# Splitting the fused activation helpers of the gate/up stage on the Scalar and Vector engines into separate steps, and reordering the calls in the prologue and the hardware loop

A Trainium2 kernel in raw Bass, reviewed for correctness before it was run.

## The reference

~~~python
import numpy as np
import jax
import jax.numpy as jnp
def _softmax(x, axis=-1):
    return jax.nn.softmax(x, axis=axis)
def _gelu(x):
    return jax.nn.gelu(x, approximate=True)
def _silu(x):
    return jax.nn.silu(x)
def _sigmoid(x):
    return jax.nn.sigmoid(x)
def _layernorm(x, axis=-1, eps=1e-05):
    m = jnp.mean(x, axis=axis, keepdims=True)
    v = jnp.var(x, axis=axis, keepdims=True)
    return (x - m) / jnp.sqrt(v + eps)
def _scatter_add(tgt, idx, src, axis=0):
    return tgt.at[idx].add(src)
def _segment_sum(src, seg, n):
    return jax.ops.segment_sum(src, seg, n)
kernel_name = 'mk_cond_resid_d4_seqx_r8_5b4a4c'
def setup_inputs(seed: int=0):
    np.random.seed(seed)
    _w = jnp.asarray
    def _rec_inputs():
        import jax
        import jax.numpy as jnp
        _rk = jax.random.key(seed)
        x = -7.109e-05 + 0.9999 * jax.random.normal(jax.random.fold_in(_rk, 1), (8, 128, 512), jnp.float32)
        _lenS = 128 - jax.random.randint(jax.random.fold_in(_rk, 7), (8,), 0, max(1, 128 // 4) + 1, jnp.int32)
        _lenS2 = 128 - jax.random.randint(jax.random.fold_in(_rk, 8), (8,), 0, max(1, 128 // 4) + 1, jnp.int32)
        itok_B_0_15 = jax.random.randint(jax.random.fold_in(_rk, 11), (8,), 0, 16, jnp.int32)
        itok_B_0_7 = jax.random.randint(jax.random.fold_in(_rk, 12), (8,), 0, 8, jnp.int32)
        itok_B_0_4 = jax.random.randint(jax.random.fold_in(_rk, 13), (8,), 0, 5, jnp.int32)
        itok_B_2_6 = jax.random.randint(jax.random.fold_in(_rk, 14), (8,), 2, 7, jnp.int32)
        return (x, itok_B_0_15, itok_B_0_7, itok_B_0_4, itok_B_2_6)
    x, itok_B_0_15, itok_B_0_7, itok_B_0_4, itok_B_2_6 = _rec_inputs()
    def _L0_cond_setup():
        import jax, jax.numpy as jnp
        import numpy as np
        MAX_LORAS = 16
        IN, OUT = (512, 512)
        B, S = (8, 256)
        key = jax.random.key(seed)
        k1, k2, k3 = jax.random.split(key, 3)
        x = jax.random.normal(k1, (B, S, IN), dtype=jnp.float32)
        adapter_ids = jax.random.randint(k2, (B,), 0, MAX_LORAS)
        weight = jax.random.normal(k3, (MAX_LORAS, OUT, IN), dtype=jnp.float32) * 0.02
        return {'x': x, 'adapter_ids': adapter_ids, 'weight': weight}
    _L0_cond_all = _L0_cond_setup()
    _L0_cond_in = {k: v for k, v in _L0_cond_all.items() if k in ('weight',)}
    del _L0_cond_all
    def _L1_cond_setup():
        import jax, jax.numpy as jnp
        import numpy as np
        TOP_K = 2
        LANG_BIAS = 5.0
        SCALING = 32.0 / 16.0
        LANGUAGE_PAD_ID = -1
        key = jax.random.key(seed)
        ks = jax.random.split(key, 6)
        B, T, D, O, E, R = (4, 256, 512, 512, 8, 16)
        x = jax.random.normal(ks[0], (B, T, D), dtype=jnp.float32)
        language_ids = jax.random.randint(ks[1], (B,), 0, E).astype(jnp.int64)
        W = jax.random.normal(ks[2], (O, D), dtype=jnp.float32) * (1.0 / np.sqrt(D))
        Wr = jax.random.normal(ks[3], (E, D), dtype=jnp.float32) * (1.0 / np.sqrt(D))
        A = jax.random.normal(ks[4], (E, R, D), dtype=jnp.float32) * (1.0 / np.sqrt(D))
        Bm = jax.random.normal(ks[5], (O, R), dtype=jnp.float32) * 0.0
        Bm = jnp.broadcast_to(Bm, (E, O, R)) + jax.random.normal(ks[5], (E, O, R), dtype=jnp.float32) * 0.02
        return {'x': x, 'language_ids': language_ids, 'W': W, 'Wr': Wr, 'A': A, 'B': Bm}
    _L1_cond_all = _L1_cond_setup()
    _L1_cond_in = {k: v for k, v in _L1_cond_all.items() if k in ('W', 'Wr', 'A', 'B')}
    del _L1_cond_all
    def _L2_cond_setup():
        import jax, jax.numpy as jnp
        import numpy as np
        B, S, D_IN, D_OUT = (8, 256, 512, 512)
        R, NUM_LABELERS = (32, 5)
        LORA_SCALING = 16 / 32
        key = jax.random.key(seed)
        k1, k2, k3, k4, k5, k6 = jax.random.split(key, 6)
        inp = {'input': jax.random.normal(k1, (B, S, D_IN), dtype=jnp.float32), 'weight': jax.random.normal(k2, (D_OUT, D_IN), dtype=jnp.float32) * 0.02, 'bias': jax.random.normal(k3, (D_OUT,), dtype=jnp.float32) * 0.02, 'lora_A': jax.random.normal(k4, (NUM_LABELERS, D_IN, R), dtype=jnp.float32) * 0.02, 'lora_B': jax.random.normal(k5, (D_OUT, R), dtype=jnp.float32) * 0.02, 'labeler_index': jax.random.randint(k6, (B,), 0, NUM_LABELERS, dtype=jnp.int64) if jax.config.jax_enable_x64 else jax.random.randint(k6, (B,), 0, NUM_LABELERS, dtype=jnp.int32)}
        return inp
    _L2_cond_all = _L2_cond_setup()
    _L2_cond_in = {k: v for k, v in _L2_cond_all.items() if k in ('weight', 'bias', 'lora_A', 'lora_B')}
    del _L2_cond_all
    def _L3_cond_setup():
        import jax, jax.numpy as jnp
        import numpy as np
        B, N, H, F = (4, 64, 512, 1376)
        L, R, RANK = (1, 16, 16)
        SCALE = 0.5
        key = jax.random.key(seed)
        ks = jax.random.split(key, 12)
        nrm = lambda k, shape, fan: jax.random.normal(k, shape, jnp.float32) * fan ** (-0.5)
        inp = {'x': jax.random.normal(ks[0], (B, N, H), jnp.float32), 'W_gate': nrm(ks[1], (F, H), H), 'W_up': nrm(ks[2], (F, H), H), 'W_down': nrm(ks[3], (H, F), F), 'A_gate': nrm(ks[4], (L, R, RANK, H), H), 'B_gate': nrm(ks[5], (L, R, F, RANK), RANK), 'A_up': nrm(ks[6], (L, R, RANK, H), H), 'B_up': nrm(ks[7], (L, R, F, RANK), RANK), 'A_down': nrm(ks[8], (L, R, RANK, F), F), 'B_down': nrm(ks[9], (L, R, H, RANK), RANK), 'lora_indices': jax.random.randint(ks[10], (B,), 0, R), 'layer_idx': 0}
        return inp
    _L3_cond_all = _L3_cond_setup()
    _L3_cond_in = {k: v for k, v in _L3_cond_all.items() if k in ('W_gate', 'W_up', 'W_down', 'A_gate', 'B_gate', 'A_up', 'B_up', 'A_down', 'B_down')}
    del _L3_cond_all
    return {'x': x, 'itok_B_0_15': itok_B_0_15, 'itok_B_0_7': itok_B_0_7, 'itok_B_0_4': itok_B_0_4, 'itok_B_2_6': itok_B_2_6, 'L0_cond_weight': _L0_cond_in['weight'], 'L1_cond_W': _L1_cond_in['W'], 'L1_cond_Wr': _L1_cond_in['Wr'], 'L1_cond_A': _L1_cond_in['A'], 'L1_cond_B': _L1_cond_in['B'], 'L2_cond_weight': _L2_cond_in['weight'], 'L2_cond_bias': _L2_cond_in['bias'], 'L2_cond_lora_A': _L2_cond_in['lora_A'], 'L2_cond_lora_B': _L2_cond_in['lora_B'], 'L3_cond_W_gate': _L3_cond_in['W_gate'], 'L3_cond_W_up': _L3_cond_in['W_up'], 'L3_cond_W_down': _L3_cond_in['W_down'], 'L3_cond_A_gate': _L3_cond_in['A_gate'], 'L3_cond_B_gate': _L3_cond_in['B_gate'], 'L3_cond_A_up': _L3_cond_in['A_up'], 'L3_cond_B_up': _L3_cond_in['B_up'], 'L3_cond_A_down': _L3_cond_in['A_down'], 'L3_cond_B_down': _L3_cond_in['B_down']}
def reference(x, itok_B_0_15, itok_B_0_7, itok_B_0_4, itok_B_2_6, L0_cond_weight, L1_cond_W, L1_cond_Wr, L1_cond_A, L1_cond_B, L2_cond_weight, L2_cond_bias, L2_cond_lora_A, L2_cond_lora_B, L3_cond_W_gate, L3_cond_W_up, L3_cond_W_down, L3_cond_A_gate, L3_cond_B_gate, L3_cond_A_up, L3_cond_B_up, L3_cond_A_down, L3_cond_B_down):
    import jax
    import jax.numpy as jnp
    def _L0_cond_ref(x, adapter_ids, weight):
        import jax, jax.numpy as jnp
        import numpy as np
        MAX_LORAS = 16
        IN, OUT = (512, 512)
        B, S = (8, 256)
        w = weight[adapter_ids]
        return jnp.einsum('bsi,boi->bso', x, w)
    def _L1_cond_ref(x, language_ids, W, Wr, A, B):
        import jax, jax.numpy as jnp
        import numpy as np
        TOP_K = 2
        LANG_BIAS = 5.0
        SCALING = 32.0 / 16.0
        LANGUAGE_PAD_ID = -1
        base = jnp.einsum('btd,od->bto', x, W)
        E = Wr.shape[0]
        logits = jnp.einsum('btd,ed->bte', x.astype(jnp.float32), Wr.astype(jnp.float32))
        expert_targets = language_ids
        valid = expert_targets >= 0
        tgt = jnp.where(valid, expert_targets, 0)
        bias = jax.nn.one_hot(tgt, E, dtype=logits.dtype) * LANG_BIAS
        bias = jnp.where(valid[:, None], bias, 0.0)
        logits = logits + bias[:, None, :]
        topw, topi = jax.lax.top_k(logits, TOP_K)
        weights = jax.nn.softmax(topw, axis=-1)
        gates = jnp.sum(jax.nn.one_hot(topi, E, dtype=weights.dtype) * weights[..., None], axis=-2)
        gates = gates.astype(x.dtype)
        h = jnp.einsum('btd,erd->bter', x, A)
        lora_out = jnp.einsum('bter,bte,eor->bto', h, gates, B)
        return base + SCALING * lora_out
    def _L2_cond_ref(input, weight, bias, lora_A, lora_B, labeler_index):
        import jax, jax.numpy as jnp
        import numpy as np
        B, S, D_IN, D_OUT = (8, 256, 512, 512)
        R, NUM_LABELERS = (32, 5)
        LORA_SCALING = 16 / 32
        base = jnp.einsum('bsi,oi->bso', input, weight) + bias
        labelers_A = lora_A[labeler_index]
        ax = jnp.einsum('bsi,bir->bsr', input, labelers_A)
        delta = jnp.einsum('bsr,or->bso', ax, lora_B)
        return base + delta * LORA_SCALING
    def _L3_cond_ref(x, W_gate, W_up, W_down, A_gate, B_gate, A_up, B_up, A_down, B_down, lora_indices, layer_idx):
        import jax, jax.numpy as jnp
        import numpy as np
        B, N, H, F = (4, 64, 512, 1376)
        L, R, RANK = (1, 16, 16)
        SCALE = 0.5
        def lora_add(base, inp, A, B):
            Ab = A[layer_idx][lora_indices]
            Bb = B[layer_idx][lora_indices]
            t = jnp.einsum('bri,bni->bnr', Ab, inp)
            return base + jnp.einsum('bor,bnr->bno', Bb, t) * SCALE
        gate = lora_add(jnp.einsum('bnh,fh->bnf', x, W_gate), x, A_gate, B_gate)
        up = lora_add(jnp.einsum('bnh,fh->bnf', x, W_up), x, A_up, B_up)
        act = jax.nn.silu(gate) * up
        down = lora_add(jnp.einsum('bnf,hf->bnh', act, W_down), act, A_down, B_down)
        return down
    x = x + _L0_cond_ref(x, itok_B_0_15, L0_cond_weight)
    x = x + _L1_cond_ref(x, itok_B_0_7, L1_cond_W, L1_cond_Wr, L1_cond_A, L1_cond_B)
    x = x + _L2_cond_ref(x, L2_cond_weight, L2_cond_bias, L2_cond_lora_A, L2_cond_lora_B, itok_B_0_4)
    x = x + _L3_cond_ref(x, L3_cond_W_gate, L3_cond_W_up, L3_cond_W_down, L3_cond_A_gate, L3_cond_B_gate, L3_cond_A_up, L3_cond_B_up, L3_cond_A_down, L3_cond_B_down, itok_B_2_6, 0)
    return x
_drawn_inputs = setup_inputs
def setup_inputs(seed=0):
    import zlib
    import numpy as np
    out = dict(_drawn_inputs(seed))
    spreads = {}
    factors = {'L1_cond_Wr': 3.28, 'L2_cond_bias': 3.813}
    for name, (base, spread) in spreads.items():
        noise = np.random.default_rng([zlib.crc32(name.encode()), seed]).standard_normal(out[name].shape)
        drawn = base * np.exp(spread * noise) if base else spread * noise
        out[name] = jnp.asarray(drawn.astype(out[name].dtype))
    for name, factor in factors.items():
        out[name] = (out[name] * factor).astype(out[name].dtype)
    return out
~~~

## The kernel before

This version passed the check below.

Parts that the change does not touch are left out, as marked.

~~~python
from contextlib import ExitStack
import concourse.bass as bass
from concourse import mybir
F32 = mybir.dt.float32
F32R = mybir.dt.float32r
I32 = mybir.dt.int32
U32 = mybir.dt.uint32
ALU = mybir.AluOpType
ACT = mybir.ActivationFunctionType
AX_X = mybir.AxisListType.X
P = 128
B, S, D = 8, 128, 512
C = D // P
T = B * S
H = 2
HB = B // H
HT = T // H
E, R = 8, 16
ER = E * R
TM1 = ER + E
R2 = 32
RG = 2 * R
FC = 11
LANG_BIAS = 5.0
SCALING1 = 2.0
SCALING = 0.5
BANK = 512
KC = C - 1
WARM_UP = 9
W0_RING = 3
def bass_four_residual_layers(nc, xT, ids0, ids1, ids2, ids3, w0, w1, aw1, b1, w2, a2, b2, bias2,
                              wgu, agu, sel, bgu, wd, ad, bd, out):
    ctx = ExitStack()
    with ctx:
# ... lines 35 to 37 left out
        KB = 1024
# ... lines 39 to 80 left out
        act_hl = at("act_hl", o_act, [FC, 2, T], F32R)
        act_f = [at(f"act_f{i}", o_slot2 + i * 2 * KB, [HT]) for i in range(2)]
        ad_raw = at("ad_raw", o_act + 80 * KB, [B, FC, R])
        ad_hl = at("ad_hl", o_ad, [B, FC, 2, R], F32R)
        td_st = at("td_st", o_slot2 + 4 * KB, [T], F32R)
        td_uv = [at(f"td_uv{i}", o_slot2 + 2 * i * KB, [HT], F32R) for i in range(H)]
        bd_raw = at("bd_raw", o_raw, [B // 2, D])
        bd_st = at("bd_st", o_bst, [B // 2, D], F32R)
# ... lines 89 to 122 left out
        bank = [ctx.enter_context(nc.psum_tensor(f"bank{i}", [P, BANK], F32)) for i in range(8)]
        def sem(name):
            return ctx.enter_context(nc.semaphore(name))
# ... lines 126 to 144 left out
        main_done = sem("main_done")
        gate_done, up_done = sem("gate_done"), sem("up_done")
        td_tm, td_done, down_done = sem("td_tm"), sem("td_done"), sem("down_done")
        w0_hi, y0_copied, x1_hi = sem("w0_hi"), sem("y0_copied"), sem("x1_hi")
        w12_hi, gap_exp, hg_hi = sem("w12_hi"), sem("gap_exp"), sem("hg_hi")
        x_hi, t2_hi, t3_uv_hi, t3_hi = sem("x_hi"), sem("t2_hi"), sem("t3_uv_hi"), sem("t3_hi")
        sel_copied, t2_uv_hi, td_uv_hi = sem("sel_copied"), sem("t2_uv_hi"), sem("td_uv_hi")
        wgu_hi, bgu_hi, silu_done, act_hi = sem("wgu_hi"), sem("bgu_hi"), sem("silu_done"), sem("act_hi")
        ad_hi, down_hi, td_hi = sem("ad_hi"), sem("down_hi"), sem("td_hi")
        w0_lo, x1_sum, x1_lo = sem("w0_lo"), sem("x1_sum"), sem("x1_lo")
# ... lines 155 to 159 left out
        t2_uv_lo, td_uv_lo, hi_lo_copied = sem("t2_uv_lo"), sem("td_uv_lo"), sem("hi_lo_copied")
        wgu_lo, bgu_ready, act_mul, act_lo = sem("wgu_lo"), sem("bgu_ready"), sem("act_mul"), sem("act_lo")
        ad_lo, down_lo, td_lo, x3_sum = sem("ad_lo"), sem("down_lo"), sem("td_lo"), sem("x3_sum")
        def w0_landed(b):
# ... lines 164 to 190 left out
        def t3_block(h, g, par):
            rows = slice(64 * par, 64 * par + 64)
            dst = t3_st[rows, g, h * HT:(h + 1) * HT].rearrange("p (q b s) -> p q b s", b=2, s=S)
            src = bank[2 + g][rows].rearrange("p (q b s) -> p q b s", b=2, s=S)
            return dst[:, :, par], src[:, :, par]
# ... lines 196 to 200 left out
        def td_block(h, par):
            rows = slice(64 * par, 64 * par + 64)
            dst = td_st[rows, h * HT:(h + 1) * HT].rearrange("p (q b s) -> p q b s", b=2, s=S)
            src = bank[2 + h][rows].rearrange("p (q b s) -> p q b s", b=2, s=S)
            return dst[:, :, par], src[:, :, par]
        DOWN_PIECES = [(o, slice(h * HT, (h + 1) * HT)) for h in range(H) for o in range(C)][:-1]
        DOWN_PIECES += [(C - 1, slice(first, first + 2 * S)) for first in (T - 4 * S, T - 2 * S)]
        def down_bank(o, cols):
            last = o == C - 1 and cols.start == T - 2 * S
            return bank[0 if last else 4 + o][:, cols.start % HT:(cols.stop - 1) % HT + 1]
        block = ctx.enter_context(nc.Block())
        @block.sync
        def _(sp):
# ... lines 214 to 248 left out
            def load_gate_up(fc, slot):
                sp.dma_start(wgu_raw[slot][:], wgu[fc]).then_inc(wgu_in[slot], 16)
                for b in range(B):
                    rows = slice(64 * (b % 2), 64 * (b % 2) + 64)
                    sp.dma_start(bgu_raw[slot][rows, b // 2], bgu[adapter3[b], fc]).then_inc(bgu_in[slot], 16)
            sp.wait_ge(w12_lo, nth["w2_3"])
# ... lines 255 to 271 left out
            for b in range(B):
                rows = slice(64 * (b % 2), 64 * (b % 2) + 64)
                sp.dma_start(bd_raw[rows, b // 2], bd[adapter3[b]]).then_inc(bd_in, 16)
            sp.wait_ge(down_lo, down_nth["wd_0"])
# ... lines 276 to 283 left out
        def _(pool):
# ... lines 285 to 290 left out
            for b in range(1, B):
                cols = slice(b * S, (b + 1) * S)
                pool.wait_ge(x_in[b], 16)
                pool.tensor_copy(xa[:, 0, 1:C, cols], x_f[:, 1:C, cols]).then_inc(x0_hi, 1)
# ... lines 295 to 301 left out
            pool.wait_ge(hi_lo_copied, 1)
            pool.memset(td_st[:].bitcast(F32), 0.0).then_inc(td_zeroed, 1)
        @block.scalar
        def _(act):
            def high(dst, src):
                return act.activation(dst, src, ACT.Copy)
            def split_hi(name):
                s, n = split_source[name]
                act.wait_ge(s, n)
                raw, hi, _ = split_views(name)
                high(hi, raw).then_inc(w12_hi, 1)
            def copy_y0(b):
                act.wait_ge(l0_tm, b + 1)
                if b >= 2:
                    act.wait_ge(l0_tr, b - 1)
                act.activation(y0[b % 2][:], bank[b % 2][:], ACT.Copy).then_inc(y0_copied, 1)
            def x1_high(b):
                cols = slice(b * S, (b + 1) * S)
                act.wait_ge(x1_sum, b + 1)
                high(xb[:, 0, :, cols], x_f[:, :, cols]).then_inc(x1_hi, 1)
            for b in range(2):
                act.dma_start(x_f[:, :, b * S:(b + 1) * S], xT[b]).then_inc(x_in[b], 16)
            for b in range(1, B):
                if b > W0_RING:
                    act.wait_ge(l0_tm, b - W0_RING + 1)
                if b == 3:
                    split_hi("aw1")
                for k in range(KC):
                    if k == KC - 1:
                        copy_y0(b - 1)
                    act.wait_ge(w0_in[b % W0_RING][k], w0_landed(b))
                    high(w0_hl[b % W0_RING][:, 0, k], w0_raw[b % W0_RING][:, 1 + k]).then_inc(w0_hi, 1)
                if b == 7:
                    split_hi("w1_0")
                    split_hi("w1_1")
                if b >= 2:
                    x1_high(b - 2)
            split_hi("w1_2")
            copy_y0(7)
            x1_high(6)
            split_hi("w1_3")
            split_hi("b1")
            def router_exp(h):
                act.wait_ge(gap_ready, h + 1)
                act.activation(gap_e[:], gap[:], ACT.Exp).then_inc(gap_exp, 1)
            def hg_high(h):
                act.wait_ge(l1_tr, h + 1)
                high(hg_hl[:, 0, h * HT:(h + 1) * HT], bank[0][:]).then_inc(hg_hi, 1)
            def x_high(l, h, o):
                n = number(l, h, o)
                dst = (xa if l == 1 else xb)[:, 0, o, h * HT:(h + 1) * HT]
                act.wait_ge(x_sum, n + 1)
                high(dst, x_f[:, o, h * HT:(h + 1) * HT]).then_inc(x_hi, 1)
            router_exp(0)
            x1_high(7)
            hg_high(0)
            split_hi("a2")
            for o in range(C):
                x_high(1, 0, o)
                split_hi(f"w2_{o}")
            router_exp(1)
            hg_high(1)
            split_hi("b2")
            for o in range(C):
                x_high(1, 1, o)
            def t2_uv_high(h):
                act.wait_ge(l2_tm, h + 1)
                high(uv[0:2 * R2, h * HT:(h + 1) * HT], bank[h][0:2 * R2]).then_inc(t2_uv_hi, 1)
            def t2_high(h):
                act.wait_ge(t2_done, h + 1)
                high(t2_st[:, h * HT:(h + 1) * HT], bank[2 + h][:]).then_inc(t2_hi, 1)
            def gate_up_hi(fc, slot, uses, free):
                act.wait_ge(wgu_in[slot], 16 * uses)
                if free is not None:
                    act.wait_ge(up_done, free)
                high(wgu_hl[slot][:, 0], wgu_raw[slot][:]).then_inc(wgu_hi, 1)
                act.wait_ge(bgu_in[slot], 16 * B * uses)
                high(bgu_st[slot][:], bgu_raw[slot][:]).then_inc(bgu_hi, 1)
            t2_uv_high(0)
            act.wait_ge(sel_in, 16)
            high(sel_r[:], sel_raw[:, 0:4 * P].rearrange("p (g m) -> p g m", g=4)).then_inc(sel_copied, 1)
            split_hi("agu")
            t2_high(0)
            for o in range(C):
                x_high(2, 0, o)
            t2_uv_high(1)
            gate_up_hi(0, 0, 1, None)
            t2_high(1)
            gate_up_hi(1, 1, 1, None)
            for o in range(C):
                x_high(2, 1, o)
            def t3_uv_high(h):
                act.wait_ge(l3_tm, h + 1)
                high(uv[0:2 * RG, h * HT:(h + 1) * HT], bank[h][0:2 * RG]).then_inc(t3_uv_hi, 1)
            def t3_high(h):
                act.wait_ge(t3_done, h + 1)
                act.wait_ge(t3_zeroed, 1)
                for g, par in T3_BLOCKS:
                    dst, src = t3_block(h, g, par)
                    high(dst, src).then_inc(t3_hi, 1)
            def silu_and_high(fc, h):
                n = 2 * fc + h
                act.wait_ge(gate_done, n + 1)
                act.activation(act_f[h][:], bank[4 + 2 * h][:], ACT.Silu).then_inc(silu_done, 1)
                act.wait_ge(act_mul, n + 1)
                high(act_hl[:, fc, 0, h * HT:(h + 1) * HT], act_f[h][:]).then_inc(act_hi, 1)
            def down_split_hi(name):
                s, n, raw, hl = down_splits[name]
                act.wait_ge(s, n)
                high(hl[:] if name == "bd" else hl[:, 0], raw[:]).then_inc(down_hi, 1)
            def td_uv_high(h):
                act.wait_ge(td_tm, h + 1)
                high(td_uv[h][0:2 * R], bank[h][0:2 * R]).then_inc(td_uv_hi, 1)
            def td_high(h):
                act.wait_ge(td_done, h + 1)
                act.wait_ge(td_zeroed, 1)
                for par in range(2):
                    dst, src = td_block(h, par)
                    high(dst, src).then_inc(td_hi, 1)
            t3_uv_high(0)
            t3_high(0)
            t3_uv_high(1)
            silu_and_high(0, 0)
            t3_high(1)
            silu_and_high(0, 1)
            with act.Fori(0, 4) as i:
                for u in range(2):
                    fc = 2 * i + 1 + u
                    gate_up_hi(fc + 1, u, i + 2 if u == 0 else i + 2, 4 * i + 2 + 2 * u)
                    for h in range(H):
                        if h == 0:
                            act.wait_ge(act_lo, 2 * fc - 1)
                        else:
                            act.wait_ge(act_lo, 2 * fc)
                        silu_and_high(fc, h)
            act.wait_ge(ad_in, 16 * B)
            high(ad_hl[:, :, :, 0], ad_raw[:]).then_inc(ad_hi, 1)
            gate_up_hi(FC - 1, 0, 6, 2 * (FC - 2))
            down_split_hi("wd_0")
            for fc in (FC - 2, FC - 1):
                for h in range(H):
                    act.wait_ge(act_lo, 2 * fc - 1 + h)
                    silu_and_high(fc, h)
            act.wait_ge(up_done, 2 * FC)
            down_split_hi("wd_1")
            down_split_hi("bd")
            act.wait_ge(act_lo, 2 * FC)
            td_uv_high(0)
            down_split_hi("wd_2")
            td_high(0)
            down_split_hi("wd_3")
            td_uv_high(1)
            td_high(1)
        @block.vector
        def _(dve):
            def low(dst, src, hi):
                return dve.tensor_tensor(dst, src, hi.bitcast(F32), ALU.subtract)
            def split_lo(name):
                raw, hi, lo = split_views(name)
                dve.wait_ge(w12_hi, nth[name])
                if name == "b2":
                    low(hi[64:P], raw[64:P], hi[64:P]).then_inc(w12_lo, 1)
                else:
                    low(lo, raw, hi).then_inc(w12_lo, 1)
            def x1_add(b):
                cols = slice(b * S, (b + 1) * S)
                dve.wait_ge(l0_tr, b + 1)
                dve.tensor_tensor(x_f[:, :, cols], bank[2 + b % 2][:].rearrange("p (c t) -> p c t", c=C),
                                  x_f[:, :, cols], ALU.add).then_inc(x1_sum, 1)
            def x1_low(b):
                cols = slice(b * S, (b + 1) * S)
                dve.wait_ge(x1_hi, b + 1)
                low(xb[:, 1, :, cols], x_f[:, :, cols], xb[:, 0, :, cols]).then_inc(x1_lo, 1)
            def sum_ranks1(h, j):
                dve.wait_ge(l1_tm, HB * h + j + 1)
                dve.tensor_reduce(h_sum[h][:, j], thin1_bank(h, j)[:, 0:2 * TM1].rearrange(
                    "p (k n) -> p n k", k=2), AX_X, ALU.add).then_inc(ranks_summed, 1)
            steps = [0]
            def step(ins):
                steps[0] += 1
                ins.then_inc(router_step, 1)
                dve.wait_ge(router_step, steps[0])
            def bias_of_language():
                dve.wait_ge(lang_in, 16)
                dve.wait_ge(iota_ready, 1)
                step(dve.tensor_copy(lang_f[:], lang_i[:]))
                step(dve.tensor_tensor(lang_bias[:], iota_e[:].unsqueeze(1).to_broadcast([P, B, E]),
                                       lang_f[:].unsqueeze(2).to_broadcast([P, B, E]), ALU.is_equal))
                step(dve.tensor_scalar(lang_bias[:], lang_bias[:], LANG_BIAS, None, ALU.mult))
            for q in range(4):
                last = dve.memset(lo_rows16[32 * q:32 * q + 32], -1.0 * (q % 2))
            last.then_inc(masks_ready, 1)
            for b in range(1, B):
                if b == 3:
                    split_lo("aw1")
                for k in range(KC):
                    dve.wait_ge(w0_hi, KC * (b - 1) + k + 1)
                    low(w0_hl[b % W0_RING][:, 1, k], w0_raw[b % W0_RING][:, 1 + k],
                        w0_hl[b % W0_RING][:, 0, k]).then_inc(w0_lo, 1)
                if b == 7:
                    split_lo("w1_0")
                    split_lo("w1_1")
                x1_add(b - 1)
                if b >= 2:
                    x1_low(b - 2)
                if b == 4:
                    bias_of_language()
                if b >= 5:
                    sum_ranks1(0, b - 5)
            split_lo("w1_2")
            sum_ranks1(0, 3)
            def router(h):
                bcast = [P, HB, E]
                if h == 1:
                    for j in range(HB):
                        sum_ranks1(1, j)
                dve.wait_ge(ranks_summed, HB * h + HB)
                step(dve.tensor_tensor(logits[:], h_sum[h][:, :, ER:TM1], lang_bias[:, HB * h:HB * h + HB], ALU.add))
                for j in range(HB):
                    ins = dve.max(top_v[:, j], logits[:, j])
                step(ins)
                if h == 1:
                    dve.wait_ge(gap_exp, 1)
                dve.tensor_tensor(gap[:], top_v[:, :, 1], top_v[:, :, 0], ALU.subtract).then_inc(gap_ready, 1)
                for j in range(HB):
                    ins = dve.max_index(top_i[:, j], top_v[:, j], logits[:, j])
                step(ins)
                step(dve.tensor_copy(top_f[:], top_i[:, :, 0:2]))
                for k in range(2):
                    dve.tensor_tensor(eq[:, k], iota_e[:].unsqueeze(1).to_broadcast(bcast),
                                      top_f[:, :, k:k + 1].to_broadcast(bcast), ALU.is_equal)
                dve.wait_ge(gap_exp, h + 1)
                step(dve.tensor_scalar(gate_w[:, 0], gap_e[:], 1.0, None, ALU.add))
                step(dve.reciprocal(gate_w[:, 1], gate_w[:, 0]))
                step(dve.tensor_scalar(gate_w[:, 2], gate_w[:, 1], SCALING1, None, ALU.mult))
                step(dve.tensor_tensor(gate_w[:, 3], gate_w[:, 2], gap_e[:], ALU.mult))
                for k in range(2):
                    ins = dve.tensor_tensor(eq[:, k], eq[:, k],
                                            gate_w[:, 2 + k].unsqueeze(2).to_broadcast(bcast), ALU.mult)
                step(ins)
                step(dve.tensor_tensor(logits[:], eq[:, 0], eq[:, 1], ALU.add))
                dve.tensor_tensor(h_gated[h][:].rearrange("p j (e r) -> p j e r", e=E),
                                  h_sum[h][:, :, 0:ER].rearrange("p j (e r) -> p j e r", e=E),
                                  logits[:].unsqueeze(3).to_broadcast([P, HB, E, R]),
                                  ALU.mult).then_inc(h_gated_ready, 1)
            def hg_low(h):
                cols = slice(h * HT, (h + 1) * HT)
                dve.wait_ge(hg_hi, h + 1)
                low(hg_hl[:, 1, cols], bank[0][:], hg_hl[:, 0, cols]).then_inc(hg_lo, 1)
            def x_add(l, h, o):
                n = number(l, h, o)
                dst = x_f[:, o, h * HT:(h + 1) * HT]
                dve.wait_ge(main_done, n + 1)
                if l == 1:
                    ins = dve.tensor_tensor(dst, bank[4 + n % 4][:], dst, ALU.add)
                else:
                    ins = dve.scalar_tensor_tensor(out=dst, in0=bank[4 + n % 4][:], scalar=bias_sb[:, o:o + 1],
                                                   in1=dst, op0=ALU.add, op1=ALU.add)
                ins.then_inc(x_sum, 1)
            def x_low(l, h, o):
                cols = slice(h * HT, (h + 1) * HT)
                xs = xa if l == 1 else xb
                dve.wait_ge(x_hi, number(l, h, o) + 1)
                low(xs[:, 1, o, cols], x_f[:, o, cols], xs[:, 0, o, cols]).then_inc(x_lo, 1)
            router(0)
            split_lo("w1_3")
            x1_add(7)
            x1_low(6)
            x1_low(7)
            split_lo("b1")
            hg_low(0)
            split_lo("a2")
            def residual(l, h, between):
                for o in range(C + 1):
                    if o < C:
                        x_add(l, h, o)
                    if o > 0:
                        x_low(l, h, o - 1)
                        if between:
                            split_lo(between.pop(0))
            residual(1, 0, ["w2_0", "w2_1", "w2_2"])
            router(1)
            split_lo("w2_3")
            hg_low(1)
            split_lo("b2")
            residual(1, 1, [])
            dve.wait_ge(bias_in, 16)
            def t2_uv_low(h):
                cols = slice(h * HT, (h + 1) * HT)
                dve.wait_ge(t2_uv_hi, h + 1)
                low(uv[2 * R2:4 * R2, cols], bank[h][0:2 * R2], uv[0:2 * R2, cols]).then_inc(t2_uv_lo, 1)
            def t2_low(h):
                cols = slice(h * HT, (h + 1) * HT)
                dve.wait_ge(masks_ready, 1)
                dve.wait_ge(t2_hi, h + 1)
                dve.scalar_tensor_tensor(out=t2_st[:, cols], in0=t2_st[:, cols].bitcast(F32),
                                         scalar=lo_rows16[:, 0:1], in1=bank[2 + h][:], op0=ALU.mult,
                                         op1=ALU.add).then_inc(t2_lo, 1)
            def gate_up_lo(fc, slot, n):
                dve.wait_ge(wgu_hi, n)
                low(wgu_hl[slot][:, 1], wgu_raw[slot][:], wgu_hl[slot][:, 0]).then_inc(wgu_lo, 1)
                dve.wait_ge(bgu_hi, n)
                dve.scalar_tensor_tensor(out=bgu_st[slot][:], in0=bgu_st[slot][:].bitcast(F32),
                                         scalar=lo_rows16[:, 0:1], in1=bgu_raw[slot][:],
                                         op0=ALU.mult, op1=ALU.add).then_inc(bgu_ready, 1)
            t2_uv_low(0)
            dve.wait_ge(sel_in, 16)
            dve.tensor_copy(hi_lo[:], sel_raw[:, 4 * P:4 * P + 1]).then_inc(hi_lo_copied, 1)
            split_lo("agu")
            t2_low(0)
            residual(2, 0, [])
            t2_uv_low(1)
            gate_up_lo(0, 0, 1)
            t2_low(1)
            gate_up_lo(1, 1, 2)
            residual(2, 1, [])
            def t3_uv_low(h):
                cols = slice(h * HT, (h + 1) * HT)
                dve.wait_ge(t3_uv_hi, h + 1)
                low(uv[2 * RG:4 * RG, cols], bank[h][0:2 * RG], uv[0:2 * RG, cols]).then_inc(t3_uv_lo, 1)
            def t3_low(h):
                if h == 0:
                    dve.wait_ge(hi_lo_copied, 1)
                for i, (g, par) in enumerate(T3_BLOCKS):
                    dst, src = t3_block(h, g, par)
                    dve.wait_ge(t3_hi, 4 * h + i + 1)
                    dve.scalar_tensor_tensor(out=dst, in0=dst.bitcast(F32),
                                             scalar=hi_lo[64 * par:64 * par + 64, 0:1],
                                             in1=src, op0=ALU.mult, op1=ALU.add).then_inc(t3_lo, 1)
            def mul_and_low(fc, h):
                n = 2 * fc + h
                cols = slice(h * HT, (h + 1) * HT)
                dve.wait_ge(silu_done, n + 1)
                dve.wait_ge(up_done, n + 1)
                dve.tensor_tensor(act_f[h][:], bank[5 + 2 * h][:], act_f[h][:], ALU.mult).then_inc(act_mul, 1)
                dve.wait_ge(act_hi, n + 1)
                low(act_hl[:, fc, 1, cols], act_f[h][:], act_hl[:, fc, 0, cols]).then_inc(act_lo, 1)
            def down_split_lo(name):
                _, _, raw, hl = down_splits[name]
                dve.wait_ge(down_hi, down_nth[name])
                if name == "bd":
                    dve.scalar_tensor_tensor(out=hl[:], in0=hl[:].bitcast(F32), scalar=lo_rows16[:, 0:1],
                                             in1=raw[:], op0=ALU.mult, op1=ALU.add).then_inc(down_lo, 1)
                else:
                    low(hl[:, 1], raw[:], hl[:, 0]).then_inc(down_lo, 1)
            def td_uv_low(h):
                dve.wait_ge(td_uv_hi, h + 1)
                low(td_uv[h][2 * R:4 * R], bank[h][0:2 * R], td_uv[h][0:2 * R]).then_inc(td_uv_lo, 1)
            def td_low(h):
                dve.wait_ge(td_hi, 2 * h + 2)
                for par in range(2):
                    dst, src = td_block(h, par)
                    dve.scalar_tensor_tensor(out=dst, in0=dst.bitcast(F32), scalar=hi_lo[64 * par:64 * par + 64, 0:1],
                                             in1=src, op0=ALU.mult, op1=ALU.add).then_inc(td_lo, 1)
            def x3_add(i):
                o, cols = DOWN_PIECES[i]
                dst = x_f[:, o, cols]
                dve.wait_ge(down_done, i + 1)
                dve.tensor_tensor(dst, down_bank(o, cols), dst, ALU.add).then_inc(x3_sum, 1)
            t3_uv_low(0)
            t3_low(0)
            t3_uv_low(1)
            mul_and_low(0, 0)
            t3_low(1)
            mul_and_low(0, 1)
            with dve.Fori(0, 4) as i:
                for u in range(2):
                    fc = 2 * i + 1 + u
                    gate_up_lo(fc + 1, u, fc + 2)
                    for h in range(H):
                        mul_and_low(fc, h)
            dve.wait_ge(ad_hi, 1)
            low(ad_hl[:, :, :, 1], ad_raw[:], ad_hl[:, :, :, 0]).then_inc(ad_lo, 1)
            gate_up_lo(FC - 1, 0, FC)
            down_split_lo("wd_0")
            for fc in (FC - 2, FC - 1):
                for h in range(H):
                    mul_and_low(fc, h)
            down_split_lo("wd_1")
            down_split_lo("bd")
            td_uv_low(0)
            down_split_lo("wd_2")
            td_low(0)
            down_split_lo("wd_3")
            for i in range(C):
                x3_add(i)
            td_uv_low(1)
            td_low(1)
            for i in range(C, len(DOWN_PIECES)):
                x3_add(i)
        @block.tensor
        def _(pe):
            def transposes(dst, srcs):
                for k, src in enumerate(srcs):
                    ins = pe.transpose(dst[:, k * P:(k + 1) * P], src, ident[:])
                return ins
            def transpose_y0(b):
                pe.wait_ge(y0_copied, b + 1)
                if b >= 2:
                    pe.wait_ge(x1_sum, b - 1)
                transposes(bank[2 + b % 2], [y0[b % 2][:, c * P:(c + 1) * P] for c in range(C)]).then_inc(l0_tr, 1)
            def thin1(h, j):
                b = HB * h + j
                cols = slice(b * S, (b + 1) * S)
                pe.wait_ge(x1_lo, b + 1)
                if h == 1:
                    pe.wait_ge(x1_sum, B)
                    pe.wait_ge(hg_lo, 1)
                for c in range(C):
                    for k in range(2):
                        ins = pe.matmul(thin1_bank(h, j)[:, 0:2 * TM1], xb[:, k, c, cols],
                                        aw1_hl[:, c].rearrange("p k n -> p (k n)"),
                                        start=(c == 0 and k == 0), stop=(c == C - 1 and k == 1))
                ins.then_inc(l1_tm, 1)
            pe.wait_ge(ident_ready, 1)
            for _ in range(WARM_UP):
                pe.matmul(bank[7][:, 0:P], ident[:], ident[:], start=True, stop=True)
            for b in range(B):
                cols = slice(b * S, (b + 1) * S)
                raw = w0_raw[b % W0_RING]
                pe.wait_ge(x_in[b], 16)
                if b >= 2:
                    pe.wait_ge(y0_copied, b - 1)
                if b == 0:
                    for c in range(C):
                        pe.wait_ge(w0c_in[c], 16)
                        ins = pe.matmul(bank[0][:], x_f[:, c, cols], raw[:, c], start=(c == 0), stop=(c == C - 1))
                else:
                    pe.wait_ge(w0_in[b % W0_RING][0], w0_landed(b))
                    pe.matmul(bank[b % 2][:], x_f[:, 0, cols], raw[:, 0], start=True,
                              stop=False).then_inc(w0_raw_used, 1)
                    pe.wait_ge(x0_lo, b)
                    hl = w0_hl[b % W0_RING]
                    for k in range(KC):
                        if k == 1:
                            transpose_y0(b - 1)
                        pe.wait_ge(w0_lo, KC * (b - 1) + k + 1)
                        pe.matmul(bank[b % 2][:], xa[:, 0, 1 + k, cols], hl[:, 0, k], start=False, stop=False)
                        pe.matmul(bank[b % 2][:], xa[:, 0, 1 + k, cols], hl[:, 1, k], start=False, stop=False)
                        ins = pe.matmul(bank[b % 2][:], xa[:, 1, 1 + k, cols], hl[:, 0, k], start=False,
                                        stop=(k == KC - 1))
                ins.then_inc(l0_tm, 1)
                if b == 3:
                    pe.wait_ge(w12_lo, nth["aw1"])
                if 3 <= b < 7:
                    thin1(0, b - 3)
            def split_product(dst, w_hi, w_lo, x, h, start, stop, cols=None):
                if cols is None:
                    cols = slice(h * HT, (h + 1) * HT)
                pe.matmul(dst, w_hi, x[0][:, cols], start=start, stop=False)
                pe.matmul(dst, w_hi, x[1][:, cols], start=False, stop=False)
                return pe.matmul(dst, w_lo, x[0][:, cols], start=False, stop=stop)
            def base(l, h, o):
                n = number(l, h, o)
                x, hl = (xb, w1_hl) if l == 1 else (xa, w2_hl)
                if n < 4:
                    pe.wait_ge(ranks_summed, n + 1)
                else:
                    pe.wait_ge(x_sum, n - 3)
                pe.wait_ge(w12_lo, nth[f"w{l}_{o}"])
                for c in range(C):
                    split_product(bank[4 + n % 4][:], hl[:, 0, o, c], hl[:, 1, o, c], (x[:, 0, c], x[:, 1, c]), h,
                                  c == 0, False)
            def lora1(h, o):
                n = number(1, h, o)
                cols = slice(o * P, (o + 1) * P)
                split_product(bank[4 + n % 4][:], b1_hl[:, 0, cols], b1_hl[:, 1, cols],
                              (hg_hl[:, 0], hg_hl[:, 1]), h, False, True).then_inc(main_done, 1)
            for h in range(H):
                if h == 1:
                    for j in range(HB):
                        thin1(1, j)
                for o in range(3):
                    base(1, h, o)
                    if h == 0 and o == 0:
                        transpose_y0(B - 1)
                pe.wait_ge(h_gated_ready, h + 1)
                transposes(bank[0], [h_gated[h][:, j] for j in range(HB)]).then_inc(l1_tr, 1)
# ... lines 780 to 794 left out
            def delta2(h, o):
                pe.matmul(bank[4 + number(2, h, o) % 4][:], b2_st[:, o * P:(o + 1) * P],
                          t2_st[:, h * HT:(h + 1) * HT], start=False, stop=True).then_inc(main_done, 1)
            pe.wait_ge(w12_lo, nth["a2"])
            for h in range(H):
# ... lines 800 to 803 left out
                pe.wait_ge(t2_uv_lo, h + 1)
                pe.matmul(bank[2 + h][:], sel_r[:, 2], uv[:, h * HT:(h + 1) * HT], start=True,
                          stop=True).then_inc(t2_done, 1)
                base(2, h, 1)
# ... lines 808 to 817 left out
            def sum_ranks(h):
# ... lines 819 to 821 left out
                for g in range(2):
                    ins = pe.matmul(bank[2 + g][:], sel_r[:, g], uv[:, h * HT:(h + 1) * HT], start=True, stop=True)
                ins.then_inc(t3_done, 1)
            def gate_up_main(g, h, slot):
# ... lines 826 to 829 left out
            def gate_up_lora(g, h, slot):
                for q in range(2):
                    pair = 2 * h + q
                    ins = pe.matmul(bank[4 + 2 * h + g][:, q * 2 * S:(q + 1) * 2 * S], bgu_st[slot][:, pair, g],
                                    t3_st[:, g, pair * 2 * S:(pair + 1) * 2 * S], start=False, stop=(q == 1))
                ins.then_inc(up_done if g else gate_done, 1)
            pe.wait_ge(w12_lo, nth["agu"])
            thin3(0)
# ... lines 838 to 853 left out
            with pe.Fori(0, (FC - 1) // 2) as i:
                for u in range(2):
# ... lines 856 to 859 left out
                    for h in range(H):
                        pe.wait_ge(silu_done, 2 * fc - 1 + h)
                        gate_up_main(0, h, slot)
                        gate_up_lora(0, h, slot)
                        pe.wait_ge(act_mul, 2 * fc - 1 + h)
                        gate_up_main(1, h, slot)
                        gate_up_lora(1, h, slot)
# ... lines 867 to 877 left out
            def down_main(h, i):
                o, cols = DOWN_PIECES[i]
                pe.wait_ge(down_lo, down_nth[f"wd_{o}"])
                if h == 0:
                    pe.wait_ge(act_mul, 2 * FC - 1 + o // 2)
                else:
                    pe.wait_ge(x3_sum, o + 1)
# ... lines 885 to 887 left out
            def down_lora(i):
                o, cols = DOWN_PIECES[i]
                for first in range(cols.start, cols.stop, 2 * S):
                    pair_cols = slice(first, first + 2 * S)
                    dst = down_bank(o, cols)[:, first - cols.start:first - cols.start + 2 * S]
                    ins = pe.matmul(dst, bd_st[:, first // (2 * S), o * P:(o + 1) * P],
# ... lines 894 to 911 left out
def kernel(**inputs):
# ... lines 913 to 920 left out
    def padded(w, axis):
        shape = list(w.shape)
        shape[axis] = FC * P
        z = np.zeros(shape, w.dtype)
        z[tuple(slice(0, n) for n in w.shape)] = w
        return z
    def stacked(w, copies):
# ... lines 928 to 961 left out
    for name, v in arrays.items():
        v = np.ascontiguousarray(v)
        feed[f"in_{name}"] = v
        args.append(nc.dram_tensor(f"in_{name}", v.shape, mb.dt.from_np(v.dtype), kind="ExternalInput").ap())
    out = nc.dram_tensor("out_0", (C, P, T), mb.dt.float32, kind="ExternalOutput").ap()
# ... lines 967 to 970 left out
~~~

## The change

The change breaks `silu_and_high` into `silu` and `act_high`, and `mul_and_low` into `act_product` and `act_low`, so that the steps of one chunk's activation can be interleaved with other work. In the prologue the second half's t3 evacuation runs between the first half's Silu and its high part, so neither engine idles while the other finishes. In the steady loop the Scalar engine issues its Silus without stopping after each one for the Vector product. The arithmetic and the hi/lo split of the activations stay the same.

~~~diff
--- before.py
+++ after.py
@@ -398,13 +398,13 @@
                 act.wait_ge(t3_zeroed, 1)
                 for g, par in T3_BLOCKS:
                     dst, src = t3_block(h, g, par)
                     high(dst, src).then_inc(t3_hi, 1)
-            def silu_and_high(fc, h):
-                n = 2 * fc + h
-                act.wait_ge(gate_done, n + 1)
+            def silu(fc, h):
+                act.wait_ge(gate_done, 2 * fc + h + 1)
                 act.activation(act_f[h][:], bank[4 + 2 * h][:], ACT.Silu).then_inc(silu_done, 1)
-                act.wait_ge(act_mul, n + 1)
+            def act_high(fc, h):
+                act.wait_ge(act_mul, 2 * fc + h + 1)
                 high(act_hl[:, fc, 0, h * HT:(h + 1) * HT], act_f[h][:]).then_inc(act_hi, 1)
             def down_split_hi(name):
                 s, n, raw, hl = down_splits[name]
                 act.wait_ge(s, n)
@@ -420,11 +420,13 @@
                     high(dst, src).then_inc(td_hi, 1)
             t3_uv_high(0)
             t3_high(0)
             t3_uv_high(1)
-            silu_and_high(0, 0)
+            silu(0, 0)
             t3_high(1)
-            silu_and_high(0, 1)
+            act_high(0, 0)
+            silu(0, 1)
+            act_high(0, 1)
             with act.Fori(0, 4) as i:
                 for u in range(2):
                     fc = 2 * i + 1 + u
                     gate_up_hi(fc + 1, u, i + 2 if u == 0 else i + 2, 4 * i + 2 + 2 * u)
@@ -432,17 +434,19 @@
                         if h == 0:
                             act.wait_ge(act_lo, 2 * fc - 1)
                         else:
                             act.wait_ge(act_lo, 2 * fc)
-                        silu_and_high(fc, h)
+                        silu(fc, h)
+                    act_high(fc, h)
             act.wait_ge(ad_in, 16 * B)
             high(ad_hl[:, :, :, 0], ad_raw[:]).then_inc(ad_hi, 1)
             gate_up_hi(FC - 1, 0, 6, 2 * (FC - 2))
             down_split_hi("wd_0")
             for fc in (FC - 2, FC - 1):
                 for h in range(H):
                     act.wait_ge(act_lo, 2 * fc - 1 + h)
-                    silu_and_high(fc, h)
+                    silu(fc, h)
+                    act_high(fc, h)
             act.wait_ge(up_done, 2 * FC)
             down_split_hi("wd_1")
             down_split_hi("bd")
             act.wait_ge(act_lo, 2 * FC)
@@ -627,15 +631,16 @@
                     dve.wait_ge(t3_hi, 4 * h + i + 1)
                     dve.scalar_tensor_tensor(out=dst, in0=dst.bitcast(F32),
                                              scalar=hi_lo[64 * par:64 * par + 64, 0:1],
                                              in1=src, op0=ALU.mult, op1=ALU.add).then_inc(t3_lo, 1)
-            def mul_and_low(fc, h):
+            def act_product(fc, h):
                 n = 2 * fc + h
-                cols = slice(h * HT, (h + 1) * HT)
                 dve.wait_ge(silu_done, n + 1)
                 dve.wait_ge(up_done, n + 1)
                 dve.tensor_tensor(act_f[h][:], bank[5 + 2 * h][:], act_f[h][:], ALU.mult).then_inc(act_mul, 1)
-                dve.wait_ge(act_hi, n + 1)
+            def act_low(fc, h):
+                cols = slice(h * HT, (h + 1) * HT)
+                dve.wait_ge(act_hi, 2 * fc + h + 1)
                 low(act_hl[:, fc, 1, cols], act_f[h][:], act_hl[:, fc, 0, cols]).then_inc(act_lo, 1)
             def down_split_lo(name):
                 _, _, raw, hl = down_splits[name]
                 dve.wait_ge(down_hi, down_nth[name])
@@ -660,24 +665,28 @@
                 dve.tensor_tensor(dst, down_bank(o, cols), dst, ALU.add).then_inc(x3_sum, 1)
             t3_uv_low(0)
             t3_low(0)
             t3_uv_low(1)
-            mul_and_low(0, 0)
+            act_product(0, 0)
             t3_low(1)
-            mul_and_low(0, 1)
+            act_low(0, 0)
+            act_product(0, 1)
+            act_low(0, 1)
             with dve.Fori(0, 4) as i:
                 for u in range(2):
                     fc = 2 * i + 1 + u
                     gate_up_lo(fc + 1, u, fc + 2)
                     for h in range(H):
-                        mul_and_low(fc, h)
+                        act_product(fc, h)
+                        act_low(fc, h)
             dve.wait_ge(ad_hi, 1)
             low(ad_hl[:, :, :, 1], ad_raw[:], ad_hl[:, :, :, 0]).then_inc(ad_lo, 1)
             gate_up_lo(FC - 1, 0, FC)
             down_split_lo("wd_0")
             for fc in (FC - 2, FC - 1):
                 for h in range(H):
-                    mul_and_low(fc, h)
+                    act_product(fc, h)
+                    act_low(fc, h)
             down_split_lo("wd_1")
             down_split_lo("bd")
             td_uv_low(0)
             down_split_lo("wd_2")
~~~

## The check

The check is the build for the chip, then a run in the instruction-level simulator with its race detector on. The run must end, and the outputs must be finite and agree with the reference within bounds. The ways it can end:

A. it passes
B. a data race: two accesses to the same memory (SBUF, PSUM or DRAM) that nothing orders, a PSUM bank conflict among them
C. a semaphore race: a wait that different increments can meet, or an increment or clear that is not ordered with a wait and can change what the wait sees
D. deadlock or hang: instructions wait on each other for ever, whether the build finds the cycle, the simulator stops, or the run times out
E. NaN or inf turns up in an output or on the way
F. wrong values: finite, but they differ from the reference by more than the check allows
G. a read of memory that was never written or still holds another tile's data, or an access out of bounds
H. the build refuses the kernel: no space, an operand or instruction that the hardware rules do not allow, or a check of the builder such as low-precision accumulation
I. the chip stops the program with an error

## The review, before the run

**Steady loop, `act_hi` against its waits (highest risk).** On the Scalar engine, `silu(fc, h)` sits inside `for h in range(H)`. `act_high(fc, h)` is indented one level less, next to the `for`. It therefore runs once per `fc`, with the leftover `h` equal to 1. On the Vector engine both `act_product(fc, h)` and `act_low(fc, h)` are inside the `h` loop. Vector thus waits on `act_hi` twice per chunk, while Scalar increments it once.

With numbers:
- After the prologue, `silu_done`, `act_mul`, `act_hi` and `act_lo` are all 2.
- First trip, `u = 0`, `fc = 1`, Scalar: `act.wait_ge(act_lo, 1)` passes. `silu(1, 0)` needs `gate_done >= 3` and brings `silu_done` to 3.
- For `h = 1`, `act.wait_ge(act_lo, 2)` passes already. `silu(1, 1)` needs `gate_done >= 4` and brings `silu_done` to 4.
- Scalar then enters `act_high(1, 1)`, which waits for `act_mul >= 4`.
- Vector: `act_product(1, 0)` needs `silu_done >= 3` and `up_done >= 3`, and brings `act_mul` to 3. `act_low(1, 0)` then waits for `act_hi >= 2 * 1 + 0 + 1 = 3`, but `act_hi` is 2.
- The fourth `act_mul` comes only from `act_product(1, 1)`, which stands behind that wait in Vector's program order. The third `act_hi` comes only from Scalar's `act_high`, which stands behind `act_mul >= 4`.

This is a closed cycle between the two engines. No other instruction increments `act_hi` or `act_mul`.

**Can the Tensor engine break the cycle?** It needs `silu_done` 1 and 2 and `act_mul` 1 and 2 for `fc = 1`, all met, so both engines do reach these waits. For `fc = 2` its `h = 1` up product waits for `act_mul >= 4` and stops too. It increments neither semaphore in the cycle.

**Prologue.** Scalar runs `silu(0, 0)`, `t3_high(1)`, `act_high(0, 0)`, `silu(0, 1)`, `act_high(0, 1)`. Vector runs `act_product(0, 0)`, `t3_low(1)`, `act_low(0, 0)`, `act_product(0, 1)`, `act_low(0, 1)`. `act_hi` reaches 1 and 2 as the waits expect. `t3_high(1)` waits only on `t3_done` and `t3_zeroed`, so it needs nothing from the postponed `act_high`. Safe.

**`act_f` reuse.** Vector overwrites it in place after `silu_done`. `act_high` reads it after `act_mul`, and `act_low` reads it after `act_hi`. The next Silu into `act_f[0]` waits for `act_lo >= 2 * fc - 1`, and into `act_f[1]` for `2 * fc`. Ordered.

**PSUM banks.** Silu reads banks 4 and 6, and the product reads banks 5 and 7. The t3 evacuation uses banks 2 and 3. Moving `t3_high(1)` ahead of `act_high(0, 0)` adds no new pair of engines on one bank and quadrant, and `t3_low` still waits per block on `t3_hi`.

**Tail.** For `fc` 9 and 10, `silu` and `act_high` are both inside the `h` loop, so those counts would be right if the loop were.

**Build and numerics.** `h` is a plain Python integer left over from the loop, so nothing in the build rejects it. Shapes and dtypes are unchanged. If the waits could pass, the high part of half 0 for `fc` 1 to 8 would never be written, but execution stops before any reader gets there.

The place that deserves the least trust is `act_high(fc, h)` after the inner loop inside `act.Fori(0, 4)`.

Chances: A 2%, B 1%, C 1%, D 94%, E 0.5%, F 0.5%, G 0.5%, H 0.5%, I 0%.

Forecast: D

## The result

The version deadlocked.

~~~text
DeadlockException: Deadlock detected!
simulate(): machine quiescent with 33 timeline(s) still parked — deadlock:
  core 0 I-2751: parked on DeviceAcquire { device: Engine { engine: PE, component: WAIT_STAGE }, role: OTHER, parts: DeviceParts { mask: 65535, mode: 0 } }
  core 0 I-2751: parked on SemWait { wait: SyncWait { sync_type: semaphore, id: 207, ant_name: Some("act_mul"), wait_mode: sem_ge_reg, wait_value: None, wait_reg: Some("PE_tmp_2701") }, receive_overhead_ns: 29 }
  core 0 I-2752: parked on DeviceAcquire { device: Engine { engine: PE, component: WAIT_STAGE }, role: OTHER, parts: DeviceParts { mask: 65535, mode: 0 } }
  core 0 I-2753: parked on DeviceAcquire { device: Engine { engine: PE, component: WAIT_STAGE }, role: OTHER, parts: DeviceParts { mask: 65535, mode: 0 } }
  core 0 I-2754: parked on DeviceAcquire { device: Engine { engine: PE, component: WAIT_STAGE }, role: OTHER, parts: DeviceParts { mask: 65535, mode: 0 } }
  core 0 I-2755: parked on DeviceAcquire { device: Engine { engine: PE, component: WAIT_STAGE }, role: OTHER, parts: DeviceParts { mask: 65535, mode: 0 } }
  core 0 I-2756: parked on DeviceAcquire { device: Engine { engine: PE, component: WAIT_STAGE }, role: OTHER, parts: DeviceParts { mask: 65535, mode: 0 } }
  core 0 I-2757: parked on DeviceAcquire { device: Engine { engine: PE, component: WAIT_STAGE }, role: OTHER, parts: DeviceParts { mask: 65535, mode: 0 } }
  core 0 I-2758: parked on DeviceAcquire { device: Engine { engine: PE, component: WAIT_STAGE }, role: OTHER, parts: DeviceParts { mask: 65535, mode: 0 } }
  core 0 I-3299: parked on SemWait { wait: SyncWait { sync_type: semaphore, id: 96, ant_name: Some("barrier_Pool_Activation_PE_DVE_SP_gather"), wait_mode: sem_ge_imm, wait_value: Some(4), wait_reg: None }, receive_overhead_ns: 8 }
  core 0 I-3428: parked on SemWait { wait: SyncWait { sync_type: semaphore, id: 207, ant_name: Some("act
~~~

## The repair

A later version passed the same check. Against the failing version:

~~~diff
--- before.py
+++ after.py
@@ -430,19 +430,19 @@
                 for u in range(2):
                     fc = 2 * i + 1 + u
                     gate_up_hi(fc + 1, u, i + 2 if u == 0 else i + 2, 4 * i + 2 + 2 * u)
                     for h in range(H):
                         if h == 0:
                             act.wait_ge(act_lo, 2 * fc - 1)
                         else:
                             act.wait_ge(act_lo, 2 * fc)
                         silu(fc, h)
-                    act_high(fc, h)
+                        act_high(fc, h)
             act.wait_ge(ad_in, 16 * B)
             high(ad_hl[:, :, :, 0], ad_raw[:]).then_inc(ad_hi, 1)
             gate_up_hi(FC - 1, 0, 6, 2 * (FC - 2))
             down_split_hi("wd_0")
             for fc in (FC - 2, FC - 1):
                 for h in range(H):
                     act.wait_ge(act_lo, 2 * fc - 1 + h)
                     silu(fc, h)
                     act_high(fc, h)
~~~

## Why

The fault is the indentation of one line in the Scalar engine's `act.Fori(0, 4)` loop. `silu(fc, h)` stands inside `for h in range(H)`. `act_high(fc, h)` stands after that loop, so it runs once per `fc`, with the leftover `h` equal to 1. The Vector loop still runs `act_product(fc, h)` and `act_low(fc, h)` for both values of `h`. Per chunk, Vector waits on two new values of `act_hi`, while Scalar increments it once.

The first trip (`i = 0`, `u = 0`, `fc = 1`) already stops. After the prologue `silu_done`, `act_mul`, `act_hi` and `act_lo` are all 2. The program order of the two engines is then:

- Scalar: `silu(1, 0)`, `silu(1, 1)`, `act_high(1, 1)`.
- Vector: `act_product(1, 0)`, `act_low(1, 0)`, `act_product(1, 1)`, `act_low(1, 1)`.

Scalar's waits on `act_lo` are for 1 and 2 and are met, so `silu_done` goes to 4. `act_high(1, 1)` then waits for `act_mul` to reach `2 * 1 + 1 + 1 = 4`. On Vector, `act_product(1, 0)` brings `act_mul` to 3. `act_low(1, 0)` then waits for `act_hi` to reach `2 * 1 + 0 + 1 = 3`.

The fourth increment of `act_mul` comes from `act_product(1, 1)`, which stands behind Vector's wait on `act_hi`. The third increment of `act_hi` comes from Scalar's `act_high`, which stands behind its own wait on `act_mul`. Each engine holds what the other waits for.

The tool's first semaphore wait fits this. PE instruction I-2751 is parked on `act_mul` with a register as the threshold, as a wait inside a hardware loop would be. In the printed PE loop that is `pe.wait_ge(act_mul, 2 * fc - 1 + h)`. If `fc` counts there as on the other engines (its definition is in left-out lines), the waits for 1, 2 and 3 are met and the one at `fc = 2`, `h = 1` needs 4. PE is therefore a victim and not part of the cycle, since it increments neither `act_mul` nor `act_hi`. The rows at PE's WAIT_STAGE are queued at the same engine.

A later row, I-3428, is parked on the same semaphore id, 207, and fits Scalar's `act_high`. The message is cut there. It shows no register values, and in the printed part neither a row tied by name to the Scalar engine nor a wait on `act_hi`. The trip comes from counting, not from the tool.

The repair changes one line: `act_high(fc, h)` moves into the `h` loop. Scalar now follows `silu(1, 0)` with `act_high(1, 0)`, which needs `act_mul` at 3 and brings `act_hi` to 3. That frees `act_low(1, 0)`, then `act_product(1, 1)`, and the second half goes the same way. The repair cures the fault and does not only silence the check: it restores the missing increment and also the write of `act_hl[:, fc, 0, ...]` for half 0 of `fc` 1 to 8, which the failing version left out.

The split into four helpers, the prologue that moves `t3_high(1)` and `t3_low(1)` forward, and the tail are unchanged by the repair and passed with it. They have no part in the fault. Issuing both Silus before the high parts is not in itself the fault either: by the same counts, a separate `for h` loop of `act_high` calls after the Silus would also avoid this cycle (not run).

## On a chip

Yes, the engines would wait on each other in the same way on a chip, because the cycle lies in the kernel's own semaphore waits and program order. The Trainium skill's page "Debugging Trainium Hangs" lists an unsatisfiable set of semaphore waits among the causes of a kernel hang; a run on a chip is not shown.

## The review in hindsight

The review was right in both cause and letter. The deciding step was to read the indentation of `act_high(fc, h)` and compare calls per chunk: "Vector thus waits on `act_hi` twice per chunk, while Scalar increments it once." It then put numbers on the first trip, 3 wanted against 2 present on `act_hi` and 4 wanted against 3 present on `act_mul`, and showed that each missing increment stands behind the other engine's wait.

It also followed the Tensor engine to its wait for `act_mul >= 4` at `fc = 2`, `h = 1`. That agrees with the PE wait on `act_mul` in the message, although the definition of `fc` in that loop is left out. Its clearance of the prologue and the tail is borne out by the repaired version, which keeps both and passes. The run shows no flaw in it.

## What to carry to other kernels

When a fused helper is split in two, count the calls of each new part per loop trip on every engine, and compare increments with the waits on them. Check the indentation of each call: a Python loop variable keeps its last value after the loop, so a call left outside can still build and then runs once per pass of the enclosing loop, with the last index. Then write both engines' calls for one trip in program order and look for two waits whose increments each stand behind the other.
